# A change to a kernel

A Trainium2 kernel in raw Bass. Each change is traced through the code before it is run; then its result is given, and at the end why.

## The inputs

From the reference program:

~~~python
kernel_name = 'mk_early_fusion_d2_tok_img768_r4_ed4753'
~~~

The reference program's inputs, by name, type and shape:

~~~text
x: float32 [2, 32, 128, 128]
txt: float32 [2, 32, 192]
L0_tok_conv_w: float32 [128, 32, 8, 8]
L0_tok_conv_b: float32 [128]
L0_tok_ln1_g: float32 [2, 128]
L0_tok_ln1_b: float32 [2, 128]
L0_tok_qkv_w: float32 [2, 128, 1536]
L0_tok_out_w: float32 [2, 512, 128]
L0_tok_out_b: float32 [2, 128]
L0_tok_ln2_g: float32 [2, 128]
L0_tok_ln2_b: float32 [2, 128]
L0_tok_ff1_w: float32 [2, 128, 512]
L0_tok_ff1_b: float32 [2, 512]
L0_tok_ff2_w: float32 [2, 512, 128]
L0_tok_ff2_b: float32 [2, 128]
L0_tok_lnf_g: float32 [128]
L0_tok_lnf_b: float32 [128]
L0_tok_head_w: float32 [128, 192]
L0_tok_head_b: float32 [192]
L0_attn_w_qkv: float32 [576, 192]
L0_attn_w_proj: float32 [192, 192]
L0_attn_b_proj: float32 [192]
L0_ffn_norm_w: float32 [192]
L0_ffn_router_w: float32 [8, 192]
L0_ffn_gate_w: float32 [8, 384, 192]
L0_ffn_up_w: float32 [8, 384, 192]
L0_ffn_down_w: float32 [8, 192, 384]
L1_attn_ln1_g: float32 [8, 192]
L1_attn_ln1_b: float32 [8, 192]
L1_attn_qw: float32 [8, 12, 16, 16]
L1_attn_qb: float32 [8, 12, 16]
L1_attn_kw: float32 [8, 12, 16, 16]
L1_attn_kb: float32 [8, 12, 16]
L1_attn_vw: float32 [8, 12, 16, 16]
L1_attn_vb: float32 [8, 12, 16]
L1_attn_ln2_g: float32 [8, 192]
L1_attn_ln2_b: float32 [8, 192]
L1_attn_w1: float32 [8, 768, 192]
L1_attn_b1: float32 [8, 768]
L1_attn_w2: float32 [8, 192, 768]
L1_attn_b2: float32 [8, 192]
L1_ffn_gate_weight: float32 [8, 192]
L1_ffn_w1: float32 [8, 192, 768]
L1_ffn_b1: float32 [8, 768]
L1_ffn_w2: float32 [8, 768, 192]
L1_ffn_b2: float32 [8, 192]
~~~

## The kernel

This version passes the check below. Parts that the changes do not touch are left out, as marked.

~~~python
from contextlib import ExitStack
import numpy as np
import concourse.bass as bass
from concourse import mybir
F32 = mybir.dt.float32
F32R = mybir.dt.float32r
I32 = mybir.dt.int32
ALU = mybir.AluOpType
ACT = mybir.ActivationFunctionType
AX = mybir.AxisListType
B = 2
D = 192
CH = (128, 64)
TILE = 96
NT = 3
TILES = B * NT
TOK = NT * TILE
IMG = 256
TXT = TOK - IMG
DT, T_LAYERS, T_HEADS, T_DH, T_FF = 128, 2, 8, 64, 512
INNER = T_HEADS * T_DH
# ... lines 22 to 25 left out
IC = INNER // 128
# ... lines 27 to 30 left out
HALF = D // 2
# ... lines 32 to 42 left out
C_LNF = C_T + T_LAYERS * C_T_N
# ... lines 44 to 46 left out
P_N = P_BQ + 4
M_B1 = 4
M_N = M_B1 + MLPC
def build(nc, a, out, stop=99):
# ... lines 51 to 53 left out
    def sem(name):
        return ctx.enter_context(nc.semaphore(name))
    with ctx:
        bank = ctx.enter_context(nc.psum_tensor("bank", [128, 8, 512], F32))
# ... lines 58 to 61 left out
        head16 = sb("head16", [128, 128])
# ... lines 63 to 88 left out
        NORM_A = 2 * T_LAYERS + 1
# ... lines 90 to 107 left out
        def norm_stats(dve, step, src, rows, norm, rms=False):
# ... lines 109 to 115 left out
            if rms:
                step(last)
                step(nc.vector.tensor_tensor(veps[:, :], mv[:, :, 0], mv[:, :, 0], ALU.mult))
                step(nc.vector.tensor_tensor(mv[:, :, 1], mv[:, :, 1], veps[:, :], ALU.add))
                last = nc.vector.memset(mv[:, :, 0], 0.0)
            last.then_inc(var_ready, 1)
        def norm_rstd(pool, norm, eps, n_step):
            pool.wait_ge(var_ready, norm + 1)
            nc.gpsimd.tensor_tensor(veps[:, :], mv[:, :, 1], eps[:, :], ALU.add).then_inc(pool_step, 1)
            pool.wait_ge(pool_step, n_step + 1)
            nc.gpsimd.tensor_tensor(rstd[:, :], veps[:, :], minus_half[:, :], ALU.pow).then_inc(rstd_ready, 1)
        def norm_apply(dve, src, dst, rows, norm):
            dve.wait_ge(rstd_ready, norm + 1)
            for i in range(TILES):
                r = rows[i % NT]
                nc.vector.tensor_scalar(dst(i), src(i), mv[0:r, i, 0:1], rstd[0:r, i:i + 1],
                                        ALU.subtract, ALU.mult).then_inc(normed, 1)
# ... lines 133 to 143 left out
        def turned_out(dve, tokens, chunks, base, gain=None, shift=None, first=4):
            for b in range(B):
                for c in range(chunks):
# ... lines 147 to 149 left out
                    if gain is None:
                        ins = nc.vector.tensor_copy(xT[0:n, c, b, 0:tokens], src)
                    elif shift is None:
                        ins = nc.vector.tensor_scalar(xT[0:n, c, b, 0:tokens], src, gain(c), None, ALU.mult)
                    else:
                        ins = nc.vector.tensor_scalar(xT[0:n, c, b, 0:tokens], src, gain(c), shift(c),
                                                      ALU.mult, ALU.add)
# ... lines 157 to 164 left out
        p_cols = sb("p_cols", [128, P_N])
# ... lines 166 to 168 left out
        l_qkv_w = sb("l_qkv_w", [128, 2, 3 * HALF])
# ... lines 170 to 175 left out
        T_TILES = T_LAYERS * TILES
# ... lines 177 to 181 left out
        t_qkv_w = tb("t_qkv_w", [128, T_LAYERS, 3 * INNER])
        t_out_w = tb("t_out_w", [128, T_LAYERS, IC, DT])
        t_ff1_w = tb("t_ff1_w", [128, T_LAYERS, T_FF])
        t_ff2_w = tb("t_ff2_w", [128, T_LAYERS, FC, DT])
        t_head_w = tb("t_head_w", [128, D])
        t_rows = tb("t_rows", [TILE, T_LAYERS * 2 * DT + D])
# ... lines 188 to 192 left out
        tkT = tb("tkT", [128, IC, B, IMG])
        tqT = tb("tqT", [128, IC, B, IMG])
        tctx = tb("tctx", [128, B, IC, 128])
        tq_max = tb("tq_max", [TILE, TILES, T_HEADS])
        tq_sum = tb("tq_sum", [TILE, TILES, T_HEADS])
        tk_max = tb("tk_max", [128, IC, B])
        tk_sum = tb("tk_sum", [128, IC, B])
        tk_rec = tb("tk_rec", [128, IC, B])
# ... lines 201 to 220 left out
        tctx_done = sem("tctx_done")
        tctx_ready = sem("tctx_ready")
        tatt_done = sem("tatt_done")
# ... lines 224 to 231 left out
        def tokenizer_sync(sp):
# ... lines 233 to 238 left out
            sp.dma_start(t_rows[:, :], a["t_rows"].to_broadcast([TILE, T_LAYERS * 2 * DT + D])).then_inc(t_w_in[1], 16)
# ... lines 240 to 244 left out
        def tokenizer_tensor(pe):
# ... lines 246 to 259 left out
            for l in range(T_LAYERS):
                turn(pe, xn, T_ROWS, 1, normed, 2 * l * TILES)
                pe.wait_ge(t_w_in[0], 16)
                for which, signal in ((0, tq_done), (2, tv_done)):
                    for i in range(TILES):
                        b, j = divmod(i, NT)
                        if i == 0 and which == 0:
                            pe.wait_ge(xT_ready, turn_base(2 * l, 0) + B)
                        if which == 0 and i >= 4:
                            pe.wait_ge(tq_maxed, l * TILES + i - 3)
                        if which == 2:
# ... lines 271 to 274 left out
                        nc.tensor.matmul(bank[0:T_ROWS[j], i % 4, :], xT[:, 0, b, j * TILE:j * TILE + T_ROWS[j]],
                                         t_qkv_w[:, l, which * INNER:(which + 1) * INNER],
                                         start=True, stop=True).then_inc(signal, 1)
                for c in range(IC):
# ... lines 279 to 281 left out
                for i in range(TILES):
# ... lines 283 to 288 left out
                    for c in range(IC):
                        if j == 0:
                            pe.wait_ge(tk_exp, (l * B + b) * IC + c + 1)
# ... lines 292 to 294 left out
                for c in range(IC):
                    if c == 0:
                        pe.wait_ge(tk_exp, (l + 1) * B * IC)
# ... lines 298 to 305 left out
                for b in range(B):
                    for c in range(IC):
                        if b == 1:
                            pe.wait_ge(tctx_ready, l * B * IC + c + 1)
# ... lines 310 to 314 left out
                        last.then_inc(tctx_done, 1)
                for c in range(IC):
                    pe.wait_ge(tqT_ready, l * IC + c + 1)
                    pe.wait_ge(tctx_ready, l * B * IC + IC + c + 1)
# ... lines 319 to 321 left out
                    last.then_inc(tatt_done, 1)
                pe.wait_ge(t_w_in[1], 32)
                for i in range(TILES):
                    b, j = divmod(i, NT)
                    r = T_ROWS[j]
                    if i == 0:
                        pe.wait_ge(tatt_ready, (l + 1) * IC)
                    if i >= 4:
                        pe.wait_ge(x_attn, l * TILES + i - 3)
                    for c in range(IC):
                        last = nc.tensor.matmul(bank[0:r, i % 4, 0:DT], tqT[:, c, b, j * TILE:j * TILE + r],
                                                t_out_w[:, l, c, :], start=(c == 0), stop=(c == IC - 1))
# ... lines 334 to 351 left out
            turn(pe, xn, T_ROWS, 1, normed, 2 * T_LAYERS * TILES)
            pe.wait_ge(xT_ready, turn_base(2 * T_LAYERS, 0) + B)
# ... lines 354 to 360 left out
        def tokenizer_scalar(act):
# ... lines 362 to 365 left out
            for l in range(T_LAYERS):
# ... lines 367 to 370 left out
                for i in range(TILES):
                    act.wait_ge(tv_done, l * TILES + i + 1)
                    nc.scalar.activation(tok_tile(tv, i), bank[0:T_ROWS[i % NT], i % 4, :], ACT.Copy).then_inc(tv_copied, 1)
                for b in range(B):
                    for c in range(IC):
                        act.wait_ge(tk_maxed, l * IC + c + 1)
# ... lines 377 to 379 left out
                for i in range(TILES):
                    act.wait_ge(tk_turned, l * TILES + i + 1)
                    nc.scalar.activation(tok_tile(tk, i), bank[0:T_ROWS[i % NT], i % 4, :], ACT.Copy).then_inc(tk_ready, 1)
                for c in range(IC):
                    act.wait_ge(tq_turned, l * IC + c + 1)
                    nc.scalar.activation(tqT[:, c, :, :].rearrange("p b n -> p (b n)"), bank[:, 4 + c, :],
                                         ACT.Copy).then_inc(tqT_ready, 1)
                for c in range(IC):
                    act.wait_ge(tatt_done, l * IC + c + 1)
                    nc.scalar.activation(tqT[:, c, :, :].rearrange("p b n -> p (b n)"), bank[:, 4 + c, :],
                                         ACT.Copy).then_inc(tatt_ready, 1)
# ... lines 391 to 394 left out
        def tokenizer_pool(pool):
            for n in range(2 * T_LAYERS + 1):
                norm_rstd(pool, n, eps5, n)
        def tokenizer_vector(dve):
# ... lines 399 to 408 left out
            for l in range(T_LAYERS):
# ... lines 410 to 413 left out
                for i in range(TILES):
# ... lines 415 to 418 left out
                    nc.vector.tensor_tensor(tok_tile(tq, i).rearrange("p (h d) -> p h d", h=T_HEADS), q,
                                            tq_max[0:r, i, :].unsqueeze(2).to_broadcast([r, T_HEADS, T_DH]),
                                            ALU.subtract).then_inc(tq_maxed, 1)
                for c in range(IC):
                    dve.wait_ge(tkT_done, l * IC + c + 1)
                    nc.vector.tensor_reduce(tk_max[:, c, :], bank[:, 4 + c, :].rearrange("p (b n) -> p b n", b=B),
                                            AX.X, ALU.max, negate=True).then_inc(tk_maxed, 1)
                for i in range(TILES):
# ... lines 427 to 429 left out
                    step(nc.vector.tensor_reduce(tq_max[0:r, i, :], q, AX.X, ALU.add))
                    step(nc.vector.reciprocal(tq_sum[0:r, i, :], tq_max[0:r, i, :]))
                    nc.vector.tensor_tensor(q, q, tq_sum[0:r, i, :].unsqueeze(2).to_broadcast([r, T_HEADS, T_DH]),
                                            ALU.mult).then_inc(tq_norm, 1)
                dve.wait_ge(tk_exp, (l + 1) * B * IC)
                step(nc.vector.reciprocal(tk_rec[:, :, :], tk_sum[:, :, :]))
                for b in range(B):
                    for c in range(IC):
                        dve.wait_ge(tctx_done, (l * B + b) * IC + c + 1)
                        nc.vector.scalar_tensor_tensor(tctx[:, b, c, :], bank[:, c, 0:128], tk_rec[:, c, b:b + 1],
                                                       head64[:, :], ALU.mult, ALU.mult).then_inc(tctx_ready, 1)
                rb = l * 2 * DT
                for i in range(TILES):
                    r = T_ROWS[i % NT]
                    last = nc.vector.tensor_tensor(tok_tile(X, i), tok_tile(X, i), t_rows[0:r, rb:rb + DT], ALU.add)
                step(last)
                for i in range(TILES):
                    r = T_ROWS[i % NT]
                    dve.wait_ge(tproj_done, l * TILES + i + 1)
                    last = nc.vector.tensor_tensor(tok_tile(X, i), tok_tile(X, i), bank[0:r, i % 4, 0:DT], ALU.add)
# ... lines 450 to 455 left out
                for i in range(TILES):
                    r = T_ROWS[i % NT]
                    last = nc.vector.tensor_tensor(tok_tile(X, i), tok_tile(X, i), t_rows[0:r, rb + DT:rb + 2 * DT], ALU.add)
                step(last)
                for i in range(TILES):
                    r = T_ROWS[i % NT]
                    dve.wait_ge(tff2_done, l * TILES + i + 1)
                    nc.vector.tensor_tensor(tok_tile(X, i), tok_tile(X, i), bank[0:r, 6 + i % 2, 0:DT],
                                            ALU.add).then_inc(x_ready, 1)
                dve.wait_ge(x_ready, (l + 1) * TILES)
            norm_stats(dve, step, lambda i: tok_tile(X, i), T_ROWS, 2 * T_LAYERS)
            norm_apply(dve, lambda i: tok_tile(X, i), lambda i: xn[0:T_ROWS[i % NT], i, 0:DT], T_ROWS, 2 * T_LAYERS)
            turned_out(dve, IMG, 1, turn_base(2 * T_LAYERS, 0), lambda c: cols[:, C_LNF:C_LNF + 1],
                       lambda c: cols[:, C_LNF + 1:C_LNF + 2])
            for i in range(TILES):
                r = T_ROWS[i % NT]
                dve.wait_ge(tff2_done, T_TILES + i + 1)
                nc.vector.tensor_tensor(H[0:r, i, :], bank[0:r, i % 4, 0:D], t_rows[0:r, T_LAYERS * 2 * DT:], ALU.add).then_inc(x_ready, 1)
# ... lines 474 to 501 left out
        xB_parts = lb("xB_parts", [128, B, TOK], F32R)
        hid_parts = lb("hid_parts", [128, MLPC, B, TOK], F32R)
        layer_tensors = ExitStack()
        def rb(name, shape, dt=F32):
            return layer_tensors.enter_context(nc.sbuf_tensor(name, shape, dt))
# ... lines 507 to 512 stand in the diff
        shift_rows = rb("shift_rows", [HEADS // 2, 2, TOK], F32R)
        probs = rb("probs", [128, 4, 2, TOK])
        v_ext = rb("v_ext", [128, TILES, HEADS, 32])
        hidT = rb("hidT", [128, MLPC, TOK])
        oT = rb("oT", [128, 2, TOK])
        o_rec = rb("o_rec", [TILE, NT, 4])
        o_tmp = rb("o_tmp", [TILE, NT, 4, DH])
        layer_tensors.close()
        a_in = sem("a_in")
# ... lines 522 to 530 stand in the diff
            sp.dma_start(a_w[0:64, 1, :], a["a_w"][128:D]).then_inc(a_in, 16)
            sp.dma_start(a_proj_w[:, 0, :], a["a_proj_w"][0:128]).then_inc(a_in, 16)
            sp.dma_start(a_proj_w[0:64, 1, :], a["a_proj_w"][128:D]).then_inc(a_in, 16)
            sp.dma_start(a_row[:, :], a["a_row"].to_broadcast([TILE, D])).then_inc(a_in, 16)
        def two_chunks(out_ap, lhs, rhs):
# ... lines 536 to 538 left out
        def attn_tensor(pe):
# ... lines 540 to 552 left out
                two_chunks(bank[0:TILE, 4 + i % 4, 0:2 * D], lambda c: xT[:, c, b, j * TILE:(j + 1) * TILE],
                           lambda c: a_w[:, c, D:3 * D]).then_inc(tv_done, 1)
            for b in range(B):
                for m in range(2):
                    n = CH[m]
# ... lines 558 to 564 stand in the diff
                        nc.tensor.matmul(bank[0:n, m, 0:n], a_kv[:, i, m * 128:m * 128 + n],
                                         a_kv[:, i, D + m * 128:D + m * 128 + n], start=(j == 0), stop=(j == NT - 1))
# ... lines 567 to 581 stand in the diff
                if i >= 4:
                    pe.wait_ge(x_attn, T_TILES + i - 3)
                two_chunks(bank[0:TILE, i % 4, 0:D], lambda c: a_attT[0:CH[c], c, b, j * TILE:(j + 1) * TILE],
                           lambda c: a_proj_w[0:CH[c], c, :]).then_inc(tproj_done, 1)
        def attn_scalar(act):
            for m in range(2):
                act.wait_ge(a_q_done, m + 1)
                nc.scalar.activation(a_qT[0:CH[m], m, :, :], bank[0:CH[m], 2 * m:2 * m + 2, 0:TOK],
                                     ACT.Copy).then_inc(a_qT_ready, 1)
            for i in range(TILES):
                act.wait_ge(tv_done, T_TILES + i + 1)
# ... lines 593 to 599 stand in the diff
            def step(ins):
                linked(dve, ins)
            dve.wait_ge(txt_in, 16 * B)
            dve.wait_ge(x_ready, T_TILES + TILES)
            norm_stats(dve, step, lambda i: H[:, i, :], full, NORM_A)
# ... lines 605 to 607 left out
            step(nc.vector.tensor_tensor(H[:, :, :], H[:, :, :], a_row[:, :].unsqueeze(1).to_broadcast([TILE, TILES, D]), ALU.add))
            for i in range(TILES):
                dve.wait_ge(tv_copied, T_TILES + i + 1)
                nc.vector.scalar_tensor_tensor(a_kabs[:, i, :], a_kv[:, i, 0:D], -1.0, a_kv[:, i, 0:D],
                                               ALU.mult, ALU.max).then_inc(a_kabs_ready, 1)
            for m in range(2):
                n = CH[m]
                dve.wait_ge(a_qT_ready, m + 1)
                nc.vector.tensor_reduce(a_qsum[0:n, m, :], a_qT[0:n, m, :, :], AX.X, ALU.add, apply_absolute_value=True)
# ... lines 617 to 623 stand in the diff
                    step(nc.vector.reciprocal(a_qsum[0:n, m, b:b + 1], a_qsum[0:n, m, b:b + 1]))
# ... lines 625 to 631 stand in the diff
            dve.wait_ge(x_attn, T_TILES + TILES)
        router_in = sem("router_in")
        gate_up_in = sem("gate_up_in")
        down_in = sem("down_in")
        router_done = sem("router_done")
# ... lines 637 to 687 left out
        def input_high(act, norms):
            for b in range(B):
                for c in range(2):
                    act.wait_ge(xT_ready, turn_base(TURN_A, norms) + 2 * b + c + 1)
                    nc.scalar.activation(xB_parts[:, b, :] if c else xA_parts[:, 0, b, :], xT[:, c, b, :], ACT.Copy).then_inc(x_hi, 1)
        def input_low(dve, base):
            for b in range(B):
                dve.wait_ge(x_hi, base + 2 * b + 1)
                nc.vector.tensor_tensor(xA_parts[:, 1, b, :], xT[:, 0, b, :], xA_parts[:, 0, b, :].bitcast(F32),
                                        ALU.subtract).then_inc(x_lo, 1)
                dve.wait_ge(x_hi, base + 2 * b + 2)
                nc.vector.tensor_tensor(xB_parts[64:128, b, :], xT[64:128, 1, b, :], xB_parts[64:128, b, :].bitcast(F32),
                                        ALU.subtract).then_inc(x_lo, 1)
# ... lines 701 to 739 left out
        def mix_scalar(act):
            def weights_high(e, down):
                if down:
                    act.wait_ge(down_in, e * 16 + 16)
                    nc.scalar.activation(down_parts[:, 0, :, :], down_w[:, :, :], ACT.Copy).then_inc(w_hi, 1)
                else:
                    act.wait_ge(gate_up_in, e * 48 + 48)
                    nc.scalar.activation(gate_up_parts[:, 0, :, :], gate_up_w[:, :, :], ACT.Copy).then_inc(w_hi, 1)
            def high(e, k):
                m, b = MIDS[k]
                act.wait_ge(mid_ready, e * len(MIDS) + k + 1)
                nc.scalar.activation(hid_parts[:, m, b, :], siluT[:, m % 2, b, :], ACT.Copy).then_inc(mid_hi, 1)
# ... lines 752 to 778 left out
        def softmax8(dve, step, logits, mixture, shape):
            step(nc.vector.tensor_reduce(m_one[:, :], logits, AX.X, ALU.max))
            nc.vector.tensor_tensor(m_work[:, :, :], logits, m_one[:, :].unsqueeze(2).to_broadcast(shape),
                                    ALU.subtract).then_inc(exp8_in, 1)
            dve.wait_ge(exp8_done, mixture)
            step(nc.vector.tensor_reduce(m_one[:, :], m_work[:, :, :], AX.X, ALU.add))
            step(nc.vector.reciprocal(m_two[:, :], m_one[:, :]))
            step(nc.vector.tensor_tensor(m_p[:, :, :], m_work[:, :, :], m_two[:, :].unsqueeze(2).to_broadcast(shape), ALU.mult))
        def mix_vector(dve):
# ... lines 788 to 790 left out
            def weights_low(e, down, quarter=None):
# ... lines 792 to 795 left out
                last = nc.vector.tensor_tensor(parts[:, 1, c, n], raw[:, c, n], parts[:, 0, c, n].bitcast(F32), ALU.subtract)
                if down or quarter == 3:
                    last.then_inc(w_lo, 1)
            def low(e, k):
                m, b = MIDS[k]
                dve.wait_ge(mid_hi, e * len(MIDS) + k + 1)
                nc.vector.tensor_tensor(hid_parts[:, F1C + m, b, :], siluT[:, m % 2, b, :], hid_parts[:, m, b, :].bitcast(F32),
                                        ALU.subtract).then_inc(mid_lo, 1)
            def run(e, last):
                for k, (m, b) in enumerate(MIDS):
# ... lines 806 to 808 left out
                    nc.vector.tensor_tensor(siluT[:, m % 2, b, :], siluT[:, m % 2, b, :], bank[:, s + b.start:s + b.stop, 0:TOK],
                                            ALU.mult).then_inc(mid_ready, 1)
# ... lines 811 to 814 left out
                for i in range(TILES):
                    dve.wait_ge(down_done, e * TILES + i + 1)
                    nc.vector.scalar_tensor_tensor(H[:, i, :], bank[0:TILE, 6 + i % 2, 0:D],
                                                   m_prob[:, bass.ds(e, 1), i:i + 1].rearrange("p e i -> p (e i)")
                                                   if not last else m_prob[:, e, i:i + 1], H[:, i, :],
                                                   ALU.mult, ALU.add).then_inc(m_added, 1)
# ... lines 821 to 829 left out
            for b in range(B):
                for c in range(2):
                    dve.wait_ge(turned, turn_base(TURN_A, 1) + 2 * b + c + 1)
                    nc.vector.tensor_scalar(xT[:, c, b, :], bank[:, 4 + 2 * b + c, 0:TOK], cols[:, C_NORMW + c:C_NORMW + c + 1],
                                            None, ALU.mult).then_inc(xT_ready, 1)
# ... lines 835 to 838 left out
            step(nc.vector.tensor_tensor(H[:, :, :], H[:, :, :], m_in[:, :, :], ALU.add))
# ... lines 840 to 842 left out
            def best(src, dst):
# ... lines 844 to 846 left out
                step(nc.vector.tensor_tensor(m_work[:, :, :], m_work[:, :, :], rank, ALU.mult))
# ... lines 848 to 851 left out
            step(nc.vector.scalar_tensor_tensor(m_rest[:, :, :], m_pick[:, :, :], -2.0, m_p[:, :, :], ALU.mult, ALU.add))
            best(m_rest, m_rest)
            step(nc.vector.tensor_tensor(m_pick[:, :, :], m_pick[:, :, :], m_rest[:, :, :], ALU.add))
            step(nc.vector.tensor_tensor(m_prob[:, :, :].rearrange("p e i -> p i e"), m_p[:, :, :], m_pick[:, :, :], ALU.mult))
# ... lines 856 to 859 left out
        def pair(name):
            return [sem(f"{name}{b}") for b in range(B)]
        l_qkv_in = sem("l_qkv_in")
# ... lines 863 to 865 left out
        w2_in = sem("w2_in")
        presets = sem("presets")
        layer_link = sem("layer_link")
        l_var = pair("l_var")
        l_eps = pair("l_eps")
# ... lines 871 to 877 stand in the diff
        lo_ready = pair("lo_ready")
        q_cleared = pair("q_cleared")
        stacked = pair("stacked")
        v_done = pair("v_done")
        v_ready = pair("v_ready")
        row_scores = pair("row_scores")
        row_taken = pair("row_taken")
        shift_turned = pair("shift_turned")
        shift_copied = pair("shift_copied")
        shift_in = [[sem(f"shift_in{b}{c}") for c in range(2)] for b in range(B)]
        scores_done = pair("scores_done")
        probs_ready = pair("probs_ready")
        pv_done = pair("pv_done")
        o_copied = pair("o_copied")
        o_turned = pair("o_turned")
        o_added = pair("o_added")
        up_done1 = pair("up_done1")
        gelu_ready = pair("gelu_ready")
        down_done1 = pair("down_done1")
        r_biased = pair("r_biased")
        r_ready = pair("r_ready")
        h_layers = sem("h_layers")
        ROWS = NT * GROUPS
        QK_UNITS = 4
        PARTS = 3
# ... lines 903 to 915 stand in the diff
            def values(self, b, n, j): pass
            def row(self, b, n, u): pass
            def shift(self, b, n, c): pass
            def scores(self, b, n, k): pass
            def exps(self, b, n, k): pass
            def weigh(self, b, n, k): pass
            def collect(self, b, n, o): pass
            def turn_back(self, b, n, o): pass
            def merge(self, b, n, o): pass
            def up(self, b, n, m): pass
            def down(self, b, n, k): pass
            def load_project(self, n): pass
            def load_mlp(self, n): pass
# ... lines 929 to 935 stand in the diff
            for c in range(2):
                s.stack(b, n, c)
            for j in range(NT):
                s.values(b, n, j)
        def mlp(s, b, n):
# ... lines 941 to 949 left out
        def half(s, b, n, mlp_of, project_of):
            o = 1 - b
            for u in range(ROWS):
# ... lines 953 to 955 left out
                if mlp_of is not None:
# ... lines 957 to 970 left out
            if mlp_of is not None:
                for k in range(ROWS - DOWN_AT, DOWNS):
                    s.down(o, mlp_of, k)
            if project_of is not None:
                s.norm(o, project_of, 0)
            s.scores(b, n, 0)
            for k in range(STEPS):
                if k + 1 < STEPS:
                    s.scores(b, n, k + 1)
                s.exps(b, n, k)
                if k >= NT and k % NT == 0:
                    s.turn_back(b, n, k // NT - 1)
# ... lines 983 to 999 stand in the diff
                if k % NT == NT - 1:
                    s.collect(b, n, k // NT)
        def begin(s):
            project(s, 0, 0)
            half(s, 0, 0, None, 0)
# ... lines 1005 to 1020 left out
        def load_qkv(sp, n):
            sp.dma_start(l_qkv_w[0:HALF, :, :].rearrange("p c n -> p (c n)"), one("qkv", n)).then_inc(l_qkv_in, 16)
        def load_project_vectors(sp, n):
            sp.dma_start(p_cols[:, :], one("p_cols", n)).then_inc(l_pvec_in, 16)
# ... lines 1025 to 1034 left out
        def layers_sync_loop(sp):
            class Sync(Steps):
                def stack(self, b, n, c):
                    if c == 0:
                        sp.wait_ge(q_cleared[b], n + 1)
                    sp.wait_ge(lo_ready[b], n * QK_UNITS + 2 * c + 2)
                    picks = (slice(0, 3, 2), slice(0, 4, 3), slice(1, 3))
                    for part, pick in enumerate(picks):
                        heads = slice(c * HEADS // 2, (c + 1) * HEADS // 2)
                        sp.dma_start(qk_stack[DH * part:DH * (part + 1), b, heads, :, :].bitcast(F32),
                                     qk_parts[:, c, pick, :].bitcast(F32)).then_inc(stacked[b], 16)
# ... lines 1046 to 1079 left out
        def layers_tensor(pe):
            class Tensor(Steps):
                def turn(self, b, n, second):
                    chunks = CH if second else (HALF, HALF)
                    for j in range(NT):
                        pe.wait_ge(l_normed[b], (2 * n + second) * NT + j + 1)
                        for c in range(2):
                            last = nc.tensor.transpose(bank[0:chunks[c], SIDE + c, j * TILE:(j + 1) * TILE],
                                                       xn[:, b * NT + j, c * chunks[0]:c * chunks[0] + chunks[c]],
                                                       ident[0:TILE, 0:TILE])
                            if j == NT - 1:
# ... lines 1091 to 1103 stand in the diff
                    else:
                        pe.wait_ge(v_ready[b], n * NT + j - 1)
                    for c in range(2):
                        last = nc.tensor.matmul(bank[0:TILE, SIDE + j % 2, c * HALF:(c + 1) * HALF],
                                                pT[:, c, j * TILE:(j + 1) * TILE], l_qkv_w[:, c, 2 * HALF:3 * HALF],
                                                start=True, stop=True)
                    last.then_inc(v_done[b], 1)
# ... lines 1111 to 1164 left out
                def up(self, b, n, m):
# ... lines 1166 to 1170 left out
                    two_chunks(bank[:, SIDE + m % 2, 0:TOK], lambda c: w1[:, c, m * 128:(m + 1) * 128],
                               lambda c: xT[:, c, b, :]).then_inc(up_done1[b], 1)
                def down(self, b, n, k):
# ... lines 1174 to 1179 left out
                    for c in range(second * MLPC // 2, (second + 1) * MLPC // 2):
                        last = nc.tensor.matmul(bank[0:TILE, SIDE + j % 2, 0:D], hidT[:, c, j * TILE:(j + 1) * TILE], w2[:, c, :],
# ... lines 1182 to 1185 left out
            pe.wait_ge(presets, 4)
# ... lines 1187 to 1190 left out
        def layers_scalar(act):
            class Scalar(Steps):
                def turn(self, b, n, second):
                    if second:
                        act.wait_ge(l_mvec_in, n * 32 + 32)
                        for c in range(2):
                            r = CH[c]
# ... lines 1198 to 1203 stand in the diff
                    nc.scalar.activation(qk_parts[:, c, 2 * which, :], bank[0:HALF, SIDE + which, 0:TOK], ACT.Identity,
                                         bias=p_cols[0:HALF, P_BQ + u:P_BQ + u + 1]).then_inc(hi_ready[b], 1)
                def shift(self, b, n, c):
                    act.wait_ge(shift_turned[b], 2 * n + c + 1)
                    nc.scalar.activation(shift_rows[:, c, :], bank[0:HEADS // 2, 5, 0:TOK], ACT.Copy).then_inc(shift_copied[b], 1)
# ... lines 1209 to 1214 left out
                                             scale=float(DH) ** -0.5).then_inc(probs_ready[b], 1)
                def up(self, b, n, m):
                    if m == 0:
                        act.wait_ge(l_mvec_in, n * 32 + 32)
                    act.wait_ge(up_done1[b], n * MLPC + m + 1)
                    nc.scalar.activation(hidT[:, m, :], bank[:, SIDE + m % 2, 0:TOK], ACT.Gelu,
                                         bias=m_cols[:, M_B1 + m:M_B1 + m + 1]).then_inc(gelu_ready[b], 1)
            s = Scalar()
            begin(s)
            with act.Fori(0, LAYERS - 1) as n:
                body(s, n)
            end(s)
        def layers_pool(pool):
            class Pool(Steps):
                def norm(self, b, n, second):
                    t = slice(b * NT, (b + 1) * NT)
                    k = 2 * n + second + 1
                    pool.wait_ge(l_var[b], k)
                    nc.gpsimd.tensor_tensor(veps[:, t], mv[:, t, 1], eps5[:, t], ALU.add).then_inc(l_eps[b], 1)
                    pool.wait_ge(l_eps[b], k)
                    nc.gpsimd.tensor_tensor(rstd[:, t], veps[:, t], minus_half[:, t], ALU.pow).then_inc(l_rstd[b], 1)
                def turn(self, b, n, second):
                    if second:
# ... lines 1238 to 1240 left out
                        nc.gpsimd.tensor_tensor(t, t, m_row[:, :].unsqueeze(1).to_broadcast([TILE, NT, D]),
                                                ALU.add).then_inc(r_biased[b], 1)
                def query(self, b, n, u):
                    if u == 0:
                        pool.wait_ge(l_turned[b], 4 * n + 2)
                        nc.gpsimd.tensor_tensor(pool_carrier[:, :], eps5[0:1, 0:1], eps5[0:1, 0:1], ALU.add)
                        nc.gpsimd.memset(qk_stack[32:STACK, b, :, 0, :].bitcast(F32), 0.0).then_inc(q_cleared[b], 1)
            nc.gpsimd.memset(v_ext[:, :, :, DH + 1:32], 0.0)
            nc.gpsimd.memset(v_ext[:, :, :, DH:DH + 1], 1.0)
            nc.gpsimd.memset(qk_stack[:, :, :, 0, :].bitcast(F32), 0.0).then_inc(presets, 1)
            pool.wait_ge(presets, 1)
            nc.gpsimd.memset(qk_stack[32:64, :, :, 1, :].bitcast(F32), 1.0).then_inc(presets, 1)
            pool.wait_ge(presets, 2)
            nc.gpsimd.memset(qk_stack[64:128, :, :, 1, :].bitcast(F32), 0.0).then_inc(presets, 1)
# ... lines 1255 to 1260 stand in the diff
            norm_rstd(pool, NORM_R, eps5, NORM_R)
            s = Pool()
            begin(s)
            with pool.Fori(0, LAYERS - 1) as n:
                body(s, n)
            end(s)
        def layers_vector(dve):
            class Vector(Steps):
# ... lines 1269 to 1276 left out
                def apply(self, b, n, second):
                    dve.wait_ge(l_rstd[b], 2 * n + second + 1)
                    for i in range(b * NT, (b + 1) * NT):
                        nc.vector.tensor_scalar(xn[:, i, :], R[:, i, :], mv[:, i, 0:1], rstd[:, i:i + 1],
                                                ALU.subtract, ALU.mult).then_inc(l_normed[b], 1)
                def turn(self, b, n, second):
                    if not second:
                        dve.wait_ge(l_pvec_in, n * 32 + 32)
# ... lines 1285 to 1291 stand in the diff
                    hi, lo = 2 * which, 2 * which + 1
                    nc.vector.scalar_tensor_tensor(qk_parts[:, c, lo, :], bank[0:HALF, SIDE + which, 0:TOK],
                                                   p_cols[0:HALF, P_BQ + u:P_BQ + u + 1], qk_parts[:, c, hi, :].bitcast(F32),
                                                   ALU.add, ALU.subtract).then_inc(lo_ready[b], 1)
                def values(self, b, n, j):
                    dve.wait_ge(v_done[b], n * NT + j + 1)
                    nc.vector.tensor_tensor(v_ext[0:TILE, b * NT + j, :, 0:DH],
                                            bank[0:TILE, SIDE + j % 2, 0:D].rearrange("p (h d) -> p h d", d=DH),
                                            p_row[:, :].rearrange("p (h d) -> p h d", d=DH), ALU.add).then_inc(v_ready[b], 1)
# ... lines 1301 to 1308 left out
                def merge(self, b, n, o):
# ... lines 1310 to 1312 left out
                    self.step(nc.vector.tensor_tensor(o_tmp[:, :, :, :], src[:, :, :, 0:DH],
                                                      o_rec[:, :, :].unsqueeze(3).to_broadcast([TILE, NT, 4, DH]), ALU.mult))
                    dst = R[:, b * NT:(b + 1) * NT, o * 64:(o + 1) * 64].rearrange("p j (h d) -> p j h d", d=DH)
                    nc.vector.tensor_tensor(dst, dst, o_tmp[:, :, :, :], ALU.add).then_inc(o_added[b], 1)
                    if o == QUADS - 1:
                        dve.wait_ge(o_added[b], n * QUADS + QUADS)
                def down(self, b, n, k):
# ... lines 1320 to 1325 left out
                    nc.vector.tensor_tensor(R[:, b * NT + j, :], R[:, b * NT + j, :], bank[0:TILE, SIDE + j % 2, 0:D],
                                            ALU.add).then_inc(r_ready[b], 1)
# ... lines 1328 to 1344 left out
            nc.vector.tensor_tensor(H[:, :, :], H[:, :, :], R[:, :, :], ALU.add).then_inc(h_layers, 1)
# ... lines 1346 to 1395 left out
        def mix2_tensor(pe):
# ... lines 1397 to 1422 left out
            with pe.Fori(0, E2) as e:
# ... lines 1424 to 1433 left out
                for i in range(TILES):
                    b, j = divmod(i, NT)
                    tokens = slice(j * TILE, (j + 1) * TILE)
                    for c in range(H2C):
# ... lines 1438 to 1443 left out
                        for x, w in ((hid_parts, 0), (hid_parts, 1), (hid2_low, 0)):
                            last = nc.tensor.matmul(bank[0:TILE, TILE_BANKS[i], 0:D], x[:, c, b, tokens], down2_parts[:, w, c, :],
                                                    start=(c == 0 and x is hid_parts and w == 0),
                                                    stop=(c == H2C - 1 and x is hid2_low))
                    last.then_inc(down2_done, 1)
        def mix2_scalar(act):
            def weights_high(e, down):
                if down:
                    act.wait_ge(w2_in, (e + LAYERS) * 16 + 16)
                    nc.scalar.activation(down2_parts[:, 0, :, :], w2[:, :, :], ACT.Copy).then_inc(w_hi, 1)
                else:
                    act.wait_ge(w1_in, e * 48 + LAYERS * 32 + 48)
                    nc.scalar.activation(up2_parts[:, 0, :, :], w1[:, :, :], ACT.Copy).then_inc(w_hi, 1)
            def high(e, k):
# ... lines 1458 to 1461 left out
                nc.scalar.activation(hid_parts[:, m, b, :], mid2[:, m % RING2, b, :], ACT.Copy).then_inc(hid2_hi, 1)
# ... lines 1463 to 1491 left out
        def mix2_vector(dve):
# ... lines 1493 to 1495 left out
            def weights_low(e, down, quarter=None):
# ... lines 1497 to 1501 left out
                last = nc.vector.tensor_tensor(parts[:, 1, c, n], raw[:, c, n], parts[:, 0, c, n].bitcast(F32), ALU.subtract)
                if down or quarter == 3:
                    last.then_inc(w_lo, 1)
            def add(e, i, gate):
                dve.wait_ge(down2_done, e * TILES + i + 1)
                nc.vector.scalar_tensor_tensor(H[:, i, :], bank[0:TILE, TILE_BANKS[i], 0:D], gate, H[:, i, :],
                                               ALU.mult, ALU.add).then_inc(y_added, 1)
            def run(e, last):
# ... lines 1510 to 1512 left out
                for k, (m, b) in enumerate(HIDS):
# ... lines 1514 to 1519 left out
                    nc.vector.tensor_tensor(hid2_low[:, m, b, :], mid2[:, m % RING2, b, :], hid_parts[:, m, b, :].bitcast(F32),
                                            ALU.subtract).then_inc(hid2_lo, 1)
                for i in range(TILES):
                    gate = s_gate[:, e, i:i + 1] if last else s_gate[:, bass.ds(e, 1), i:i + 1].rearrange("p e i -> p (e i)")
                    add(e + 1, i, gate)
# ... lines 1525 to 1545 left out
            for t in range(DIGITS):
# ... lines 1547 to 1550 left out
                nc.vector.tensor_reduce(s_count[:, :], s_reach[:, :, :], AX.X, ALU.add).then_inc(tries_counted, 1)
                dve.wait_ge(tries_total, t + 1)
                step(nc.vector.scalar_tensor_tensor(s_ok[:, :], bank[0:TILE, 1, 0:TRIES], float(PICKED), s_try[:, :],
                                                    ALU.is_ge, ALU.mult))
                step(nc.vector.tensor_reduce(s_least[:, :], s_ok[:, :], AX.X, ALU.max))
            nc.vector.tensor_scalar(above, score, s_least[:, 0:1], None, ALU.is_gt, ALU.add,
# ... lines 1557 to 1559 left out
            step(nc.vector.tensor_scalar(s_ok[:, 0:1], bank[0:TILE, 1, 0:1], -1.0, float(PICKED), ALU.mult, ALU.add))
# ... lines 1561 to 1563 left out
            step(nc.vector.tensor_tensor_scan(rank, gate, s_zero[:, :], 0.0, ALU.add, ALU.add))
            step(nc.vector.tensor_tensor(rank, rank, gate, ALU.subtract))
            step(nc.vector.tensor_tensor(rank, rank, bank[0:TILE, 2, 0:E2 * TILES], ALU.add))
            step(nc.vector.scalar_tensor_tensor(rank, rank, s_ok[:, 0:1], markf, ALU.is_lt, ALU.mult))
            step(nc.vector.tensor_tensor(rank, rank, above, ALU.add))
            nc.vector.tensor_tensor(gate, rank, score, ALU.mult).then_inc(gate_ready, 1)
            dve.wait_ge(gate_turned, 1)
            nc.vector.tensor_copy(s_gateT[:, :, :], bank[0:E2, 0:2, 0:TOK]).then_inc(gateT_ready, 1)
            for i in range(TILES):
                add(0, i, ones[0:TILE, 0:1])
# ... lines 1574 to 1579 left out
        def dbg(sp):
            for q, v in ((txt_in, 32), (g_in, 80), (router_in, 32), (gate_up_in, 48), (down_in, 16), (a_in, 80), (l_qkv_in, 16), (l_pvec_in, 32), (l_mvec_in, 32), (w1_in, 32), (w2_in, 16)):
# ... lines 1582 to 1603 left out
        def _(pool):
# ... lines 1605 to 1615 left out
            nc.gpsimd.memset(head16[:, :], 1.0).then_inc(pool_const, 1)
# ... lines 1617 to 1622 left out
            for mask, width in ((head64, T_DH), (head16, DH)):
# ... lines 1624 to 1678 left out
def layout(x):
# ... lines 1680 to 1688 left out
    p["t_out_w"] = f("L0_tok_out_w").reshape(T_LAYERS, IC, 128, DT).transpose(2, 0, 1, 3)
    p["t_ff1_w"] = f("L0_tok_ff1_w").transpose(1, 0, 2)
    p["t_ff2_w"] = f("L0_tok_ff2_w").reshape(T_LAYERS, FC, 128, DT).transpose(2, 0, 1, 3)
    p["t_head_w"] = f("L0_tok_head_w")
    p["t_rows"] = np.concatenate([v for l in range(T_LAYERS) for v in (f("L0_tok_out_b")[l], f("L0_tok_ff2_b")[l])]
# ... lines 1694 to 1696 left out
    for l in range(T_LAYERS):
# ... lines 1698 to 1710 left out
    blocks = np.zeros((LAYERS, HALF, 2, 3, HALF), np.float32)
    for h in range(HEADS):
        c, g = divmod(h, GROUPS)
        for which, n in enumerate("qkv"):
            to = slice(DH * g, DH * (g + 1)) if n == "v" else slice(g, None, GROUPS)
            blocks[:, DH * g:DH * (g + 1), c, which, to] = f(f"L1_attn_{n}w")[:, h].transpose(0, 2, 1)
    p["qkv"] = blocks.reshape(LAYERS, HALF, -1)
    half = lambda v: [col(v[k:k + HALF]) for k in range(0, v.size, HALF)]
    apart = lambda l: [col(f(f"L1_attn_{n}b")[l, GROUPS * c:GROUPS * (c + 1)].T.reshape(-1)) for c in range(2) for n in "qk"]
    per_layer = lambda of: np.stack([np.concatenate(of(l), 1) for l in range(LAYERS)])
    p["p_cols"] = per_layer(lambda l: half(f("L1_attn_ln1_g")[l]) + half(f("L1_attn_ln1_b")[l]) + apart(l))
# ... lines 1722 to 1743 left out
~~~

## The check

Each version is built for the chip and then run in the instruction-level simulator with its race detector on. The run must end, and the outputs must be finite and agree with the reference within bounds. A version can fail by a data race, a semaphore race, a deadlock, NaN or inf, wrong values, a read of memory that it has not written, or a refusal by the build. The simulator fills memory that was never written with NaN and refuses most reads of bytes that still belong to an earlier tile.

## Change 1, to the kernel above

~~~diff
--- before.py
+++ after.py
@@ -507,6 +507,8 @@
         R = rb("R", [TILE, TILES, D])
         ident_r = rb("ident_r", [TILE, TILE], F32R)
         pT = rb("pT", [128, 2, TOK])
+        pT_parts = rb("pT_parts", [128, 2, 2, TOK], F32R)
+        qk_w_parts = rb("qk_w_parts", [128, 2, 2, 2 * HALF], F32R)
         qk_parts = rb("qk_parts", [HALF, 2, 4, TOK], F32R)
         qk_stack = rb("qk_stack", [128, B, HEADS, 2, TOK], F32R)
         minus_max = rb("minus_max", [TILE, NT, HEADS], F32R)
@@ -522,9 +524,6 @@
         a_q_done = sem("a_q_done")
         a_qT_ready = sem("a_qT_ready")
         a_kabs_ready = sem("a_kabs_ready")
-        a_ctx_done = sem("a_ctx_done")
-        a_ctx_ready = sem("a_ctx_ready")
-        a_att_done = sem("a_att_done")
         a_att_ready = sem("a_att_ready")
         def attn_sync(sp):
             sp.dma_start(a_w[:, 0, :], a["a_w"][0:128]).then_inc(a_in, 16)
@@ -558,7 +557,7 @@
                     if b == 0:
                         pe.wait_ge(a_qT_ready, m + 1)
                     else:
-                        pe.wait_ge(a_ctx_ready, m + 1)
+                        pe.wait_ge(tctx_ready, T_LAYERS * B * IC + m + 1)
                     pe.wait_ge(a_kabs_ready, (b + 1) * NT)
                     for j in range(NT):
                         i = b * NT + j
@@ -567,15 +566,15 @@
                     for j in range(NT):
                         last = nc.tensor.matmul(bank[0:n, m, 256:257], a_kabs[:, b * NT + j, m * 128:m * 128 + n],
                                                 ones[0:TILE, 0:1], start=(j == 0), stop=(j == NT - 1))
-                    last.then_inc(a_ctx_done, 1)
+                    last.then_inc(tctx_done, 1)
             for b in range(B):
                 for m in range(2):
                     n = CH[m]
                     if b == 0 and m == 0:
                         pe.wait_ge(tv_copied, T_TILES + TILES)
-                    pe.wait_ge(a_ctx_ready, b * 2 + m + 1)
+                    pe.wait_ge(tctx_ready, T_LAYERS * B * IC + b * 2 + m + 1)
                     nc.tensor.matmul(bank[0:n, 4 + b * 2 + m, 0:TOK], a_ctx[0:n, b, m, 0:n], a_qT[0:n, m, b, :],
-                                     start=True, stop=True).then_inc(a_att_done, 1)
+                                     start=True, stop=True).then_inc(tatt_done, 1)
             for i in range(TILES):
                 b, j = divmod(i, NT)
                 pe.wait_ge(a_att_ready, 2 * (b + 1))
@@ -593,7 +592,7 @@
                 nc.scalar.activation(a_kv[:, i, :], bank[0:TILE, 4 + i % 4, 0:2 * D], ACT.Copy).then_inc(tv_copied, 1)
             for b in range(B):
                 for m in range(2):
-                    act.wait_ge(a_att_done, b * 2 + m + 1)
+                    act.wait_ge(tatt_done, T_LAYERS * IC + b * 2 + m + 1)
                     nc.scalar.activation(a_attT[0:CH[m], m, b, :], bank[0:CH[m], 4 + b * 2 + m, 0:TOK],
                                          ACT.Copy).then_inc(a_att_ready, 1)
         def attn_vector(dve):
@@ -617,7 +616,7 @@
             for b in range(B):
                 for m in range(2):
                     n = CH[m]
-                    dve.wait_ge(a_ctx_done, b * 2 + m + 1)
+                    dve.wait_ge(tctx_done, T_LAYERS * B * IC + b * 2 + m + 1)
                     step(nc.vector.tensor_scalar(a_ksum[0:n, b, m:m + 1], bank[0:n, m, 256:257], 1e-12, None, ALU.max))
                     step(nc.vector.tensor_scalar(a_qsum[0:n, m, b:b + 1], a_qsum[0:n, m, b:b + 1], 1e-12, None, ALU.max))
                     step(nc.vector.reciprocal(a_ksum[0:n, b, m:m + 1], a_ksum[0:n, b, m:m + 1]))
@@ -625,7 +624,7 @@
                     step(nc.vector.tensor_tensor(a_rec[0:n, b, m:m + 1], a_ksum[0:n, b, m:m + 1],
                                                  a_qsum[0:n, m, b:b + 1], ALU.mult))
                     nc.vector.scalar_tensor_tensor(a_ctx[0:n, b, m, 0:n], bank[0:n, m, 0:n], a_rec[0:n, b, m:m + 1],
-                                                   head16[0:n, 0:n], ALU.mult, ALU.mult).then_inc(a_ctx_ready, 1)
+                                                   head16[0:n, 0:n], ALU.mult, ALU.mult).then_inc(tctx_ready, 1)
             for i in range(TILES):
                 dve.wait_ge(tproj_done, T_TILES + i + 1)
                 nc.vector.tensor_tensor(H[:, i, :], H[:, i, :], bank[0:TILE, i % 4, 0:D], ALU.add).then_inc(x_attn, 1)
@@ -871,7 +870,9 @@
         l_rstd = pair("l_rstd")
         l_normed = pair("l_normed")
         l_turned = pair("l_turned")
-        pT_ready = pair("pT_ready")
+        p_high = pair("p_high")
+        p_ready = pair("p_ready")
+        P_HIGH, P_READY, P_WEIGHTS = (3, 2), (5, 4), (1, 0)
         xT_up = pair("xT_up")
         qk_done = pair("qk_done")
         hi_ready = pair("hi_ready")
@@ -903,13 +904,15 @@
         STEPS = QUADS * NT
         UNITS = 2 * STEPS
         MERGE_AT, APPLY_AT, UP_AT, FIRST_SHIFT, DOWN_AT = 0, 2, 4, 9, 13
-        QUERY_AT = 2
+        QUERY_AT = 3
         DOWNS = 2 * NT
         SIDE = 6
         class Steps:
             def norm(self, b, n, second): pass
             def apply(self, b, n, second): pass
             def turn(self, b, n, second): pass
+            def weight_parts(self, n): pass
+            def input_parts(self, b, n): pass
             def query(self, b, n, u): pass
             def split(self, b, n, u): pass
             def stack(self, b, n, c): pass
@@ -929,7 +932,10 @@
         def project(s, b, n):
             s.norm(b, n, 0)
             s.apply(b, n, 0)
+            if b == 0:
+                s.weight_parts(n)
             s.turn(b, n, 0)
+            s.input_parts(b, n)
             for u in range(QK_UNITS):
                 s.query(b, n, u)
                 s.split(b, n, u)
@@ -983,17 +989,22 @@
                 if project_of is not None:
                     if k == 0:
                         s.apply(o, project_of, 0)
-                    u = k - QUERY_AT
-                    if 1 <= u <= QK_UNITS:
-                        s.split(o, project_of, u - 1)
-                        if u % 2 == 0:
-                            s.stack(o, project_of, u // 2 - 1)
-                    if 0 <= u < QK_UNITS:
-                        s.query(o, project_of, u)
-                    if 0 <= u - QK_UNITS < NT:
-                        s.values(o, project_of, u - QK_UNITS)
+                        if o == 0:
+                            s.weight_parts(project_of)
+                    if k == QUERY_AT - 1:
+                        s.input_parts(o, project_of)
+                    if k in (QUERY_AT + 1, QUERY_AT + 2):
+                        c = k - QUERY_AT - 1
+                        for u in (2 * c, 2 * c + 1):
+                            s.split(o, project_of, u)
+                        s.stack(o, project_of, c)
+                    if k in (QUERY_AT, QUERY_AT + 1):
+                        for u in (2 * (k - QUERY_AT), 2 * (k - QUERY_AT) + 1):
+                            s.query(o, project_of, u)
+                    if QUERY_AT + 2 <= k < QUERY_AT + 2 + NT:
+                        s.values(o, project_of, k - QUERY_AT - 2)
                 s.weigh(b, n, k)
-                if project_of is not None and k == QUERY_AT - 1:
+                if project_of is not None and k == QUERY_AT - 2:
                     s.turn(o, project_of, 0)
                 if k >= NT and k % NT == 0:
                     s.merge(b, n, k // NT - 1)
@@ -1091,13 +1102,15 @@
                                 last.then_inc(l_turned[b], 1)
                 def query(self, b, n, u):
                     c, which = divmod(u, 2)
-                    if u == 0:
-                        pe.wait_ge(l_qkv_in, n * 16 + 16)
-                        pe.wait_ge(pT_ready[b], 2 * n + 2)
+                    if which == 0:
+                        pe.wait_ge(p_ready[b], P_READY[b] * n + P_WEIGHTS[b] + 3 + c)
                     if u >= 2:
                         pe.wait_ge(lo_ready[b], n * QK_UNITS + u - 1)
-                    nc.tensor.matmul(bank[0:HALF, SIDE + which, 0:TOK], l_qkv_w[:, c, which * HALF:(which + 1) * HALF],
-                                     pT[:, c, :], start=True, stop=True).then_inc(qk_done[b], 1)
+                    for w, x in ((0, 0), (0, 1), (1, 0)):
+                        last = nc.tensor.matmul(bank[0:HALF, SIDE + which, 0:TOK],
+                                                qk_w_parts[:, w, c, which * HALF:(which + 1) * HALF], pT_parts[:, x, c, :],
+                                                start=(w + x == 0), stop=(w == 1))
+                    last.then_inc(qk_done[b], 1)
                 def values(self, b, n, j):
                     if j < 2:
                         pe.wait_ge(lo_ready[b], n * QK_UNITS + QK_UNITS - 1 + j)
@@ -1198,6 +1211,13 @@
                             act.wait_ge(l_turned[b], 4 * n + 2 + c + 1)
                             nc.scalar.activation(xT[0:r, c, b, :], bank[0:r, SIDE + c, 0:TOK], ACT.Identity,
                                                  scale=m_cols[0:r, c:c + 1], bias=m_cols[0:r, 2 + c:3 + c]).then_inc(xT_up[b], 1)
+                def weight_parts(self, n):
+                    act.wait_ge(l_qkv_in, n * 16 + 16)
+                    nc.scalar.activation(qk_w_parts[:, 0, :, :], l_qkv_w[:, :, 0:2 * HALF], ACT.Copy).then_inc(p_high[0], 1)
+                def input_parts(self, b, n):
+                    for c in range(2):
+                        act.wait_ge(p_ready[b], P_READY[b] * n + P_WEIGHTS[b] + c + 1)
+                        nc.scalar.activation(pT_parts[0:HALF, 0, c, :], pT[0:HALF, c, :], ACT.Copy).then_inc(p_high[b], 1)
                 def split(self, b, n, u):
                     c, which = divmod(u, 2)
                     act.wait_ge(qk_done[b], n * QK_UNITS + u + 1)
@@ -1255,6 +1275,7 @@
             pool.wait_ge(presets, 3)
             nc.gpsimd.memset(l_qkv_w[HALF:128, :, :], 0.0)
             nc.gpsimd.memset(pT[HALF:128, :, :], 0.0)
+            nc.gpsimd.memset(pT_parts[HALF:128, :, :, :].bitcast(F32), 0.0)
             nc.gpsimd.memset(probs[TILE:128, :, :, :], 0.0)
             nc.gpsimd.memset(v_ext[TILE:128, :, :, :], 0.0).then_inc(presets, 1)
             pool.wait_ge(presets, 4)
@@ -1285,7 +1306,16 @@
                         for c in range(2):
                             dve.wait_ge(l_turned[b], 4 * n + c + 1)
                             nc.vector.tensor_scalar(pT[0:HALF, c, :], bank[0:HALF, SIDE + c, 0:TOK], p_cols[0:HALF, c:c + 1],
-                                                    p_cols[0:HALF, 2 + c:3 + c], ALU.mult, ALU.add).then_inc(pT_ready[b], 1)
+                                                    p_cols[0:HALF, 2 + c:3 + c], ALU.mult, ALU.add).then_inc(p_ready[b], 1)
+                def weight_parts(self, n):
+                    dve.wait_ge(p_high[0], P_HIGH[0] * n + 1)
+                    nc.vector.tensor_tensor(qk_w_parts[:, 1, :, :], l_qkv_w[:, :, 0:2 * HALF],
+                                            qk_w_parts[:, 0, :, :].bitcast(F32), ALU.subtract).then_inc(p_ready[0], 1)
+                def input_parts(self, b, n):
+                    for c in range(2):
+                        dve.wait_ge(p_high[b], P_HIGH[b] * n + P_WEIGHTS[b] + c + 1)
+                        nc.vector.tensor_tensor(pT_parts[0:HALF, 1, c, :], pT[0:HALF, c, :],
+                                                pT_parts[0:HALF, 0, c, :].bitcast(F32), ALU.subtract).then_inc(p_ready[b], 1)
                 def split(self, b, n, u):
                     c, which = divmod(u, 2)
                     dve.wait_ge(hi_ready[b], n * QK_UNITS + u + 1)
~~~

### Trace

1. Hunks in order.
 - Two new layer buffers: `pT_parts` [128,2,2,288] F32R (4608 B per partition) and `qk_w_parts` [128,2,2,192] F32R (3072 B).
 - `a_ctx_done`, `a_ctx_ready` and `a_att_done` are removed; their uses move to `tctx_done`, `tctx_ready` and `tatt_done` with offsets.
 - `pT_ready` becomes `p_high` and `p_ready`, with constants `P_HIGH, P_READY, P_WEIGHTS`.
 - `QUERY_AT` goes from 2 to 3. New steps `weight_parts` and `input_parts` appear in `project` and `half`; queries and splits go two per k.
 - PE `query` becomes three F32R matmuls and loses its `l_qkv_in` wait.
 - ACT and DVE gain `weight_parts` and `input_parts`. Pool gains a memset of `pT_parts[HALF:128]`.

2. Are the reused attention semaphores offset correctly? IC = 512/128 = 4. The tokenizer increments `tctx_done` and `tctx_ready` once per (l,b,c), 2*2*4 = 16, which equals `T_LAYERS * B * IC`. `tatt_done` gets 2*4 = 8 = `T_LAYERS * IC`. The attention phase then counts 17..20 on the first two and 9..12 on the third. PE alone increments the done semaphores and DVE alone `tctx_ready`, in both phases. For b=1, m=0 PE waits 17, the first attention context. The counts agree.

3. `p_ready[0]`, layer n. DVE order in `project` is weight low part, two turns, two input low parts: 5n+1; 5n+2, 5n+3; 5n+4, 5n+5. ACT input waits 5n+1+c+1 = 5n+2, 5n+3, the turns. PE query waits 5n+1+3+c = 5n+4, 5n+5, the low parts. For b=1 the turns are 4n+1, 4n+2 and the low parts 4n+3, 4n+4; the waits are 4n+c+1 and 4n+3+c. `p_high[0]`: weight 3n+1, inputs 3n+2, 3n+3; DVE waits 3n+1 and 3n+1+c+1. `p_high[1]`: 2n+1, 2n+2. Every number meets its own producer, for n = 0 and for a later n.

4. Can the new schedule cycle? In `half`: k=0 apply and weights, k=1 turn after `weigh`, k=2 inputs, k=3 queries 0 and 1, k=4 splits 0 and 1, stack 0, queries 2 and 3, k=5 splits 2 and 3, stack 1, first values. With three quads STEPS is 9, so values end at k=7. PE query 2 at k=4 waits `lo_ready` 4n+1, from a split that needs only query 0. ACT inputs at k=2 need the DVE turn at k=1, which needs PE's turn at k=1. Each of these waits looks back in the step order, and `values` j=0 waits 4n+3, from the split placed earlier at k=5. No cycle among the printed lines.

5. PSUM banks 6 and 7. Query 0 writes bank 6 after `p_ready` 5n+4, which on DVE's chain follows both turn reads. Query 1 writes bank 7 behind the same wait. Queries 2 and 3 wait for the low split, and that waits `hi_ready`, so both readers of the bank have finished. Values 0 and 1 wait 4n+3 and 4n+4. The bank of `turn_back` is in lines left out.

6. Are the part buffers overwritten too early? ACT writes `qk_w_parts` for n+1 after its own b=1 splits of layer n, each behind `act.wait_ge(qk_done[b], n * QK_UNITS + u + 1)`, so PE's reads have completed. The same wait precedes a new `pT_parts` high write; DVE gets it through `hi_ready`. DVE's next turn over `pT` follows its waits on `p_high` and `v_done`, which cover ACT's and PE's reads. Closed.

7. The removed `l_qkv_in` wait on PE: `values` still reads `l_qkv_w`. ACT waits `l_qkv_in`, raises `p_high[0]`, DVE raises `p_ready[0]`, PE waits on it in the b=0 query. For b=1 PE has already passed that point for the same n. The DMA's bytes are covered.

8. Who writes all the bytes that ACT now reads? The read is `l_qkv_w[:, :, 0:2 * HALF]`, 128 partitions. The DMA fills only `l_qkv_w[0:HALF, :, :]`, partitions 0-95. Partitions 96-127 come from Pool: `nc.gpsimd.memset(l_qkv_w[HALF:128, :, :], 0.0)`, signalled by the later `presets` increment to 4. Until now the only printed reader was PE, which has `pe.wait_ge(presets, 4)`.

9. Does ACT have such a wait? `layers_scalar` goes from its class straight to `s = Scalar()` and `begin(s)`. `begin` calls `project(s, 0, 0)`; the class starts with `turn`, so `norm` and `apply` are empty on ACT. ACT's first action in the phase is therefore `act.wait_ge(l_qkv_in, n * 16 + 16)` with n=0, value 16, and then the Copy. Nothing there names `presets`.

10. Could `l_qkv_in` carry the order? Only if the sync queue waited for `presets` before `load_qkv(sp, 0)`. That call site is left out. The DMA touches partitions 0-95, disjoint from the memset, so its data gives no need for such a wait. The layer-0 load has its own function, separate from the loop. Could ACT learn of Pool through DVE? DVE's rstd waits come after Pool's `pool.wait_ge(presets, 4)`, but ACT's first wait on a DVE product is `p_ready` in `input_parts`, after the weight Copy. DVE's own weight subtraction follows `apply`, which waits `l_rstd`; it is ordered behind the presets, so only ACT is exposed.

11. How wide is the window? Pool first runs two `v_ext` memsets and then three `qk_stack` memsets. The first clears B*HEADS*TOK = 2*12*288 = 6912 elements per partition, and each later one waits on the previous one through `presets`. The weight memset comes after those. ACT needs one satisfied DMA wait. The Trainium skill states that engines have their own instruction streams and synchronise only through semaphores, so the read and the memset are unordered. If ACT goes first it also reads never-written bytes; any NaN among them, copied into `qk_w_parts` rows 96-127, would spoil the queries, as zero rows of `pT_parts` times NaN.

12. Remaining places. `pT_parts[HALF:128]` is cleared before `presets` 4, and PE waits for that; ACT and DVE touch only 0:HALF there. The matmul operands are both F32R with K=128, output 96 by 288, inside one bank. The `start` and `stop` flags give one group: (0,0) starts, (1,0) stops. The SBUF total cannot be formed.

13. The one fault found is ACT's layer-0 read of `l_qkv_w` partitions 96-127 against Pool's memset, with no printed order. It holds on any schedule unless an unseen sync wait orders the load after the presets. A race detector should report it as a data race; a NaN or unwritten read is the nearest alternative form. The forecast is a failure by data race.

Verdict before the run: it fails with a data race (chance of passing: 12 in 100).

### Result

The version failed with a data race.

~~~text
RaceCondition: Single-core race (core 0)
READ(l_qkv_w) without proper synchronization with prior op WRITE(l_qkv_w) which is Pool instruction #47, but this READ is only synchronized with Pool instructions through #41.
Prior Instruction I-368 :  PL Memset wait:S[presets]>=3 out=[dt.float32@l_qkv_w_set+55296:[[576, 32], [1, 576]]] mode=Const constant=0 
Current Instruction I-3034 : ACT Activation wait:S[l_qkv_in]>=16 out=[dt.float32r@qk_w_parts_set:[[768, 128], [1, 384]]] in=[dt.float32@l_qkv_w_set:[[576, 128], [288, 2], [1, 192]], 0, 1, 0] func=ActivationFunctionType.Copy  update:S[p_high0]++1
~~~

## Trying a fix

Steps 8 to 10 and 13 found this fault: I-368, Pool instruction #47, is the `l_qkv_w[HALF:128]` memset, and I-3034 is ACT's weight Copy, synchronised only through Pool #41. One `presets` wait before `begin(s)` covers it; DVE's read already follows `l_rstd`.

~~~diff
--- before.py
+++ after.py
@@ -1240,4 +1240,5 @@
                     nc.scalar.activation(hidT[:, m, :], bank[:, SIDE + m % 2, 0:TOK], ACT.Gelu,
                                          bias=m_cols[:, M_B1 + m:M_B1 + m + 1]).then_inc(gelu_ready[b], 1)
+            act.wait_ge(presets, 4)
             s = Scalar()
             begin(s)
~~~

The fourth `presets` increment stands on the last memset of Pool's chain, after the one on `l_qkv_w`, so ACT's Copy comes after both. PE already waits for the same count, and no printed preset waits for ACT's layer phase, so a deadlock is unlikely. The count stays reached, so one wait serves all layers. The remaining risk is a second fault hidden by this early stop, likely around the new query schedule and left-out bank uses. Chance of passing: 85 in 100.

The patched version passed the check.

The run confirms that the one wait before `begin(s)` is enough: it cures the fault, and no second fault showed in the check; the patched version was not run on a chip. All of change 1 stays. The wait rules out any overlap of ACT's first weight Copy with Pool's preset memsets. The same wait could instead stand at the head of ACT's `weight_parts`, which was not run.

## Why change 1 failed

A reader needs an order after every writer of the rows that it reads; by the Trainium skill (architecture page) engines synchronise only through semaphores. Before the change the printed reader was PE, protected by `pe.wait_ge(presets, 4)`.

The fourth increment sits on the later memset of `v_ext[TILE:128]`, which also starts at partition 96 and so runs on the same Q7 cores, each strictly FIFO by the Trainium skill.

On a chip the order is equally missing, but the harm depends on leftovers (not run): the stale rows meet the zeroed `pT_parts[HALF:128]`, so finite leftovers contribute zero, while NaN or Inf bits would spoil layer 0's queries.

The trace in hindsight. The forecast was right, and for the reported cause: steps 8 and 9 decided it and hold. The recounted numbers hold too: 16 and 8 for the attention offsets, 5n and 4n for `p_ready`, 3n and 2n for `p_high`, 6912 elements, 4608 and 3072 bytes. Step 10's doubt about an unseen sync wait at the layer-0 load is settled by the message, which finds no such order. Steps 4 and 5 rested on left-out lines, those of the MLP's waits on banks 6 and 7 and those of `turn_back`, whose bank is not printed; the patched version passes with those lines unchanged. Step 9's empty `norm` and `apply` on ACT was inferred past left-out lines, and the wait that the message prints agrees.

To carry over. When a change gives a tensor a new reader on another engine, list every writer of the bytes that it reads, padding memsets included, and check that each is ordered before the read, by this engine's own wait or through a chain of waits; a load's semaphore covers the rows that the load writes and whatever the load was itself ordered after, but no memset or other compute write beyond that.
